# A change to a kernel

A Trainium2 kernel in raw Bass. Each change is traced through the code before it is run; then its result is given, and at the end why.

## The kernel

This version passes the check below. Parts that the changes do not touch are left out, as marked.

~~~python
import itertools
from contextlib import ExitStack
import concourse.bass as bass
from concourse import mybir
P = 128
D = 128
B = 2
N = 512
NT = B * N // P
TB = N // P
C = 96
S = 154
SC = S // 2
S1 = P
S2 = S - S1
H = 16
HD0 = D // H
HD = 64
INNER = H * HD
FF = 4 * D
EPS = 1e-5
NPAIR = B * H // 2
PAIRS = H // 2
# ... lines 24 to 29 stand in the diff
ACT = mybir.ActivationFunctionType
AX = mybir.AxisListType.X
COL = dict(bq0=0, bk0=4, nq0=8, nk0=9, ln_g=10, ln_b=11, b1=12, g1=16, c1=17, g2=18, c2=19, g3=20, c3=21, bp=22, low=30, bv0=31)
NCOL = 32
ROW = dict(bo0=0, b20=1, bo1=2, bo2=3, bf=4)
def build(nc, a, out):
    ctx = ExitStack()
    with ctx:
        def sb(name, shape, dt=F32):
            return ctx.enter_context(nc.sbuf_tensor(name, shape, dt))
        def sem(name):
            return ctx.enter_context(nc.semaphore(name))
        cols = sb("cols", [P, NCOL])
        rows = sb("rows", [P, len(ROW), D])
        ident = sb("ident", [P, P])
# ... lines 45 to 66 stand in the diff
        denw = sb("denw", [P, PAIRS // 2, 32])
        sel = sb("sel", [P, PAIRS, P], F32R)
        recw = sb("recw", [P, N], F32R)
        st6 = sb("st6", [P, TB, 6])
        mv = sb("mv", [P, TB, 2])
        rstd = sb("rstd", [P, TB, 1])
        work = sb("work", [P, 2, N])
        lnv = sb("lnv", [P, TB, 1])
        recs = work[:, 0, :]
        zeros = work[:, 0, 0:P]
        Rflat = R[:, :, :, :, :].rearrange("p a b c n -> p (a b c n)")
        Q0 = Rflat[:, 0:4 * B * N].rearrange("p (t n) -> p t n", t=4)
        K0 = Rflat[:, 4096:4096 + 4 * B * S].rearrange("p (t b k) -> p t b k", t=4, b=B)
# ... lines 80 to 89 stand in the diff
        wv0 = Vflat[0:C, 2624:2752]
        maxw0 = maxw[:, :, :, :].rearrange("p b t (a g f) -> p b t a g f", a=2, g=2)
        PT1 = PT[:, :, :, :].rearrange("p a (c h) n -> p a c h n", h=2)
        def whole0(n, half):
            k = n % 3
            at = 2752 + 2664 * half + 2 * N * k
            return Vflat[:, at:at + (2 * N if k < 2 else 4 * S)]
        ST = [ctx.enter_context(nc.psum_tensor(f"ST{i}", [P, 2, N], F32)) for i in range(2)]
        PV = ctx.enter_context(nc.psum_tensor("PV", [P, N], F32))
        DEN = ctx.enter_context(nc.psum_tensor("DEN", [P, N], F32))
        M = [ctx.enter_context(nc.psum_tensor(f"M{i}", [P, N], F32)) for i in range(2)]
        ld = {k: sem(f"ld_{k}") for k in ("xT0", "xT1", "wq0", "wk0", "ctxT", "wv0", "cols", "rows", "x", "ident", "wo0", "sel",
# ... lines 102 to 116 left out
        warm_set = sem("warm_set")
# ... lines 118 to 134 left out
        class Phase:
            def __init__(self, name, first, rows_of_chunk, chunks):
# ... lines 137 to 141 left out
                self.proj = sem(f"{name}_proj")
# ... lines 143 to 147 left out
                self.pv = sem(f"{name}_pv")
# ... lines 149 to 151 left out
        cross_att = Phase("cross", NPAIR, SC, 2)
        def pair(g):
            ph = self_att if g < NPAIR else cross_att
# ... lines 155 to 162 stand in the diff
        recw_done = sem("recw_done")
        spread_done = sem("spread_done")
        norm_done = sem("norm_done")
        o_done = [sem(f"o_done{i}") for i in range(3)]
        xc_done = [sem(f"xc_done{i}") for i in range(4)]
        t_done = [sem(f"t_done{i}") for i in range(4)]
        xn_done = [sem(f"xn_done{i}") for i in range(4)]
# ... lines 170 to 172 left out
        w2_done = sem("w2_done")
        w2_read = sem("w2_read")
        resid_done = sem("resid_done")
        v_done = [sem("v1_done"), sem("v2_done")]
        va_done = [sem("v1a_done"), sem("v2a_done")]
        wp_done = sem("wp_done")
        gate_done = sem("gate_done")
        glu_done = sem("glu_done")
        wf_done = sem("wf_done")
# ... lines 182 to 187 stand in the diff
        dve_step = sem("dve_step")
        pool_step = sem("pool_step")
        ring, side, max_bank, turn0_bank = {}, {}, [], {}
        def bank(key):
            return ST[ring[key]]
        def half_bank(key):
            return M[side[key]][:, :] if key in side else ST[ring[key]][:, 0, :]
# ... lines 195 to 221 left out
        def rows_of(b, half=None):
            return (TB * b, TB) if half is None else (TB * b + TB // 2 * half, TB // 2)
        def queries_of(half):
            return slice(N + HN * half, N + HN * (half + 1))
        block = ctx.enter_context(nc.Block())
        @block.tensor
        def _(pe):
# ... lines 229 to 237 left out
            def claim_m(freed=None, count=0):
# ... lines 239 to 241 left out
                if freed is None:
                    m_count[0] += 1
                    freed, count = m_free, m_count[0]
# ... lines 245 to 252 left out
            def loaded(*keys):
                for key in keys:
                    if key not in seen:
                        seen.add(key)
                        pe.wait_ge(ld[key], 16)
# ... lines 258 to 281 left out
            def values0():
# ... lines 283 to 285 left out
                for b in range(B):
                    k = b * S
                    pe.matmul(u[:, b * D:(b + 1) * D], ctxT[:, k:k + S1], wv0, start=True, stop=True)
                    for g in range(4):
                        at, w = slice(2 * D + 32 * b, 2 * D + 32 * b + 32), slice(32 * g, 32 * g + 32)
# ... lines 291 to 326 left out
            def scores0(n, *units):
                b, t = n // TB, n % TB
                q = slice(b * N, (b + 1) * N)
                for u in units:
                    if u == 0:
                        pe.wait_ge(less0, n + 1)
                    done = scores0_count(n, u)
                    if b == 0:
                        scores0_bank[n, u] = len(m_uses) % 2
                        claim_m(exp0_done, done)
                        dst = (M[scores0_bank[n, u]][:, :],)
                        heads = (u,) if u < 4 else ()
                    else:
                        s = claim(("s0", n, u), exp0_done, done)
                        dst = (s[:, 0, :], s[:, 1, :])
# ... lines 342 to 349 left out
            def weigh0(n, c):
# ... lines 351 to 359 left out
                if c == 0:
                    for g in range(4):
                        at = b * 512 + g * P + 32 * t
                        pe.matmul(half0_bank[t // 2][32 * g:32 * g + 32, :], V0all[:, at:at + 32], PT0[:, n % 2, g, :],
                                  start=(t % 2 == 0), stop=False)
                else:
                    if n == 0:
                        pe.wait_ge(v0_last, 5)
                    at = (b * TB + t) * P
                    pe.matmul(half0_bank[t // 2][:, :], V0last[:, at:at + P], PT0[:, n % 2, 4, :],
                              start=False, stop=(t % 2 == 1)).then_inc(pv0_done, 1)
            def to_queries0(b, s):
                pe.wait_ge(cp0_done, 2 * b + s + 1)
                u = claim(("n0", b, s), mul0_done, 2 * b + s + 1)
                for qt in range(TB):
                    at = b * N + qt * P
                    ins = pe.transpose(u[:, 0, qt * P:(qt + 1) * P], AT[:, 5 + s, at:at + P], ident[:, :])
                ins.then_inc(tn0_full, 1)
            def back0(b):
                pe.wait_ge(mul0_done, 2 * b + 2)
                u = claim_half(("b0", b), norm0_done, b + 1, b == 1)
                for qt in range(TB):
                    at = b * N + qt * P
                    ins = pe.transpose(u[:, qt * P:(qt + 1) * P], AT[:, 7, at:at + P], ident[:, :])
                ins.then_inc(back0_full, 1)
            def out0(b):
# ... lines 386 to 391 left out
                ins.then_inc(o_done[0], 1)
            def turn(n, b, among_maxima=True):
                pe.wait_ge(xc_done[n], b + 1)
# ... lines 395 to 398 left out
            def hidden(b):
                loaded("w1")
                pe.wait_ge(xn_done[0], b + 1)
# ... lines 402 to 412 left out
            def second(b):
# ... lines 414 to 430 left out
                ins.then_inc(w2_done, 1)
            pe.wait_ge(warm_set, 1)
# ... lines 433 to 503 left out
            weigh0(6, 1)
            scores0(7, 1)
# ... lines 506 to 532 stand in the diff
                    pe.wait_ge(ph.hi, i + 1)
                r = R[:, g % 3, 0]
                m = claim_m()
                for qt, at in ((c, 0),) if ph is self_att else ((2 * c, 0), (2 * c + 1, S)):
                    ins = pe.matmul(m[:, at:at + ph.NK], r[head(h), 0, qt * P:(qt + 1) * P], r[head(h), 1, 0:ph.NK],
# ... lines 538 to 571 left out
            def weigh(g, c):
# ... lines 573 to 575 left out
                if c == 0 and g in (0, PAIRS, NPAIR):
                    pe.wait_ge(va_done[g // NPAIR], 4 if g == NPAIR else TB * (b + 1))
                if c == 0 and g >= 1:
                    old, o = pair(g - 1)
                    pe.wait_ge(old.pvs, o + 1)
# ... lines 581 to 583 left out
                if c == ph.NC - 1:
                    ins.then_inc(ph.pv, 1)
            def denominators(g):
                ph, i = pair(g)
                j = i % PAIRS
                if j % 2 == 0:
                    return
                pe.wait_ge(ph.sum, i + 1)
# ... lines 592 to 605 stand in the diff
                        ins = pe.matmul(DEN[64 + 32 * h:96 + 32 * h, :], denw[0:SC, PAIRS // 2 - 1, :], PT1[0:SC, g % 2, c, h, :],
                                        start=False, stop=(c == 1))
                ins.then_inc(cross_att.den, 1)
            def spread_inverse(k, m, among_maxima=False):
                pe.wait_ge(recw_done, k + 1)
                done = 4 * k + m + 1
# ... lines 612 to 619 left out
            def attention_out(n, b):
# ... lines 621 to 628 left out
                ins.then_inc(o_done[n], 1)
            def gated(n):
                pe.wait_ge(xn_done[3], 1)
                if n == 0:
                    pe.wait_ge(m_free, m_count[0])
                elif n == 1:
                    claim(("wp", n), glu_done, n + 1)
                elif n == 2:
                    pe.wait_ge(glu_done, 1)
# ... lines 638 to 646 stand in the diff
                for v in range(2):
                    for w in range(2):
                        ins = pe.matmul(u[:, v, HN * w:HN * (w + 1)], sel[:, 4 * k + 2 * v + w, :],
                                        recw[:, HN * half:HN * (half + 1)], start=True, stop=True)
                ins.then_inc(spread_done, 1)
            def out_last(half):
                pe.wait_ge(norm_done, 12 + 2 * (half + 1))
                pe.wait_ge(glu_done, 3)
                for t in range(TB // 2):
                    at = N + HN * half + t * P
                    for j in range(PAIRS):
                        ins = pe.matmul(M[half][:, t * P:(t + 1) * P], AT[:, j, at:at + P], Wo[:, j, :],
                                        start=(j == 0), stop=(j == PAIRS - 1))
                ins.then_inc(o_done[2], 1)
            def turn_last(half):
                pe.wait_ge(xc_done[3], half + 2)
                first, count = rows_of(1, half)
                for t in range(count):
                    ins = pe.transpose(M[half][:, t * P:(t + 1) * P], XC[:, first + t, :], ident[:, :])
# ... lines 666 to 677 stand in the diff
                    at = (first + t) * P
                    for m in range(4):
                        ins = pe.matmul(dst[:, t * P:(t + 1) * P], AT[:, m, at:at + P], wf[:, m, :], start=(m == 0), stop=(m == 3))
                ins.then_inc(wf_done, 1)
            def start_attention():
# ... lines 683 to 689 stand in the diff
                    if c in (1, 2):
                        to_queries0(1, c - 1)
                pe.wait_ge(consts_set, 1)
                turn_pair(0)
            def all_scores(g):
                ph, i = pair(g)
# ... lines 696 to 738 left out
            def attention():
                start_attention()
                for g in range(NG - 1):
# ... lines 742 to 749 left out
                    for c in range(pair(g)[0].units):
                        weigh(g, c)
                    if g == 21:
# ... lines 753 to 759 stand in the diff
            last_denominators()
            for n in range(1, 4):
# ... lines 762 to 778 left out
        def _(sp):
            def load(key, dst, src):
                sp.dma_start(dst, src).then_inc(ld[key], 16)
            load("xT0", xnT[:, 0:N], a["xT"][:, 0:N])
            load("wq0", wq0, a["wq0"])
            load("ctxT", ctxT[:, 0:B * S], a["ctxT"])
            load("wk0", wk0, a["wk0"])
            load("cols", cols[:, :], a["cols"])
            load("xT1", xnT[:, N:2 * N], a["xT"][:, N:2 * N])
# ... lines 788 to 809 stand in the diff
            stores = (rows_of(0), rows_of(1, 0), rows_of(1, 1))
            for k, (first, count) in enumerate(stores):
                sp.wait_ge(y_done, k + 1)
                b, t = first // TB, first % TB
                sp.dma_start(y[:, b, t:t + count], X[:, first:first + count, :]).then_inc(stored, 16)
            sp.wait_ge(stored, 16 * len(stores))
        @block.gpsimd
        def _(pool):
            steps = [0]
            def link(ins):
                steps[0] += 1
                ins.then_inc(pool_step, 1)
                pool.wait_ge(pool_step, steps[0])
            pool.memset(ctxT[:, B * S:B * S + 8], 0.0).then_inc(pad_zero, 1)
# ... lines 824 to 837 left out
            pool.memset(V0last, 0.0).then_inc(v0_last, 1)
            pool.wait_ge(ld["sel"], 16)
            pool.tensor_copy(sel[:, :, :].rearrange("p j m -> p (j m)"), selflat).then_inc(consts_set, 1)
            pool.wait_ge(consts_set, 1)
            def diagonal0(b):
                pool.wait_ge(split_done[b], 3)
                for g in range(4):
                    r = slice(32 * g, 32 * g + 32)
                    pool.tensor_copy(K0d[b][r, :, 32 * g:32 * g + S2], K0[r, :, b, S1:S]).then_inc(k0d_done, 1)
# ... lines 847 to 857 left out
            pool.wait_ge(k0d_zero, B)
            diagonal0(0)
            for n in range(3, 6):
# ... lines 861 to 863 left out
                dst = split_parts(n)[0]
                w = S if n % 3 == 2 else N
                pool.tensor_tensor(dst, whole0(n, 1).rearrange("p (t k) -> p t k", k=w),
                                   whole0(n, 0).rearrange("p (t k) -> p t k", k=w), ALU.add).then_inc(split_done[1], 1)
            diagonal0(1)
            pool.wait_ge(ld["x"], 16)
            pool.wait_ge(ld["rows"], 16)
# ... lines 871 to 876 stand in the diff
                pool.tensor_tensor(x, x, O[:, TB * b:TB * (b + 1), :], ALU.add).then_inc(resid_done, 1)
            add_first(0)
            def add_bias(n, name, b, half=None):
                if n == 1:
                    pool.wait_ge(xc_done[1], b + 1)
                first, count = rows_of(b, half)
                for t in range(first, first + count):
                    ins = pool.tensor_tensor(X[:, t, :], X[:, t, :], rows[:, ROW[name], :], ALU.add)
                ins.then_inc(bias_done[n], 1)
            def normal(n, b, src):
# ... lines 887 to 892 left out
                for t in range(TB):
                    ins = pool.tensor_scalar(XC[:, TB * b + t, :], src[:, TB * b + t, :], mv[:, t, 0:1], rstd[:, t, 0:1],
                                             ALU.subtract, ALU.mult)
                ins.then_inc(xc_done[n], 1)
            add_bias(1, "bo1", 0)
            for g in range(NG):
                ph, i = pair(g)
# ... lines 900 to 905 stand in the diff
                if g in (13, 21):
                    normal(2, g // 8 - 1, X)
# ... lines 908 to 920 stand in the diff
                    pool.wait_ge(ph.exp, ph.units * i + c + 1)
                    ins = pool.tensor_tensor(s, s, p[:, c], ALU.add)
                ins.then_inc(ph.sum, 1)
                if g == 14:
                    pool.wait_ge(xc_done[2], 1)
                    add_bias(2, "bo2", 0)
                if g == 21:
                    pool.wait_ge(xc_done[2], 2)
                    add_bias(2, "bo2", 1)
                if g == 29:
                    pool.wait_ge(xc_done[3], 1)
                    add_bias(3, "bf", 0)
            for half in range(2):
                pool.wait_ge(xc_done[3], half + 2)
                add_bias(3, "bf", 1, half)
        @block.scalar
        def _(act):
            steps = [0]
            def link(ins):
                steps[0] += 1
                ins.then_inc(act_step, 1)
                act.wait_ge(act_step, steps[0])
            exp_ln = "natural_log_exp_and_others"
            act.preload_act_table_set(exp_ln)
            act.wait_ge(ld["cols"], 16)
            def whole(n):
# ... lines 947 to 950 left out
                dst = whole0(n, 0)
                for t in (2 * k,) if n < 2 else (2 * k, 2 * k + 1) if k < 2 else range(4):
                    w, at, bias = (N, t % 2, COL["bq0"] + t) if k < 2 else (S, t, COL["bk0"] + t)
                    ins = act.activation(dst[:, at * w:(at + 1) * w], proj0_bank(n, t), ACT.Identity, bias=cols[:, bias:bias + 1])
                ins.then_inc(full_done, 1)
            def lead0(n):
                k = n % 3
                dst = whole0(n, 0)
# ... lines 959 to 961 left out
                lead = whole0(n, 1).bitcast(F32R)
# ... lines 963 to 968 left out
            def exponentials0(n, *units):
                for u in units:
# ... lines 971 to 975 left out
                    elif u < 2:
                        ins = act.activation(PT0[:, n % 2, 2 * u:2 * u + 2, :], bank(("s0", n, u))[:, :, :], ACT.Exp,
                                             scale=HD0 ** -0.5)
# ... lines 979 to 981 left out
            def values0():
# ... lines 983 to 985 left out
                for b in range(B):
                    act.activation(V0cells[:, 8 * b:8 * b + 8, ::3, 0:HD0],
                                   u[:, b * D:(b + 1) * D].rearrange("p (k t e) -> p k t e", t=2, e=HD0), ACT.Copy)
                    at = 2 * D + 32 * b
# ... lines 990 to 992 left out
            def copy_half0(b, s):
                act.wait_ge(pv0_done, TB * b + 2 * s + 2)
                act.activation(AT[:, 5 + s, b * N:(b + 1) * N], half0_bank[s][:, :], ACT.Copy).then_inc(cp0_done, 1)
            def values_bias0(b):
                act.wait_ge(back0_full, b + 1)
                act.activation(AT[:, 4, b * N:(b + 1) * N], half_bank(("b0", b)), ACT.Identity,
                               bias=cols[:, COL["bv0"]:COL["bv0"] + 1]).then_inc(norm0_done, 1)
            def gelus(b):
                for n in (2 * b, 2 * b + 1):
                    act.wait_ge(w1_done, n + 1)
                    for mm in range(2):
                        m = 2 * (n % 2) + mm
                        act.activation(AT[:, m, b * N:(b + 1) * N], bank(("w1", n))[:, mm, :], ACT.Gelu,
                                       bias=cols[:, COL["b1"] + m:COL["b1"] + m + 1]).then_inc(gelu_done, 1)
                act.preload_act_table_set(exp_ln)
            def root(n, b):
                act.wait_ge(var_done[n], b + 1)
                link(act.activation(lnv[:, :, :], mv[:, :, 1:2], ACT.Ln))
                act.activation(rstd[:, :, :], lnv[:, :, :], ACT.Exp, scale=-0.5).then_inc(rs_done[n], 1)
            def scale_features(n, b):
# ... lines 1013 to 1019 stand in the diff
                act.wait_ge(v_done[n], t + 1)
                if among_maxima:
                    for v in range(2):
                        ins = act.activation(V[0:r, t, N * v:N * (v + 1)], half_bank(("v", n, t, v))[0:r], ACT.Copy)
                else:
                    ins = act.activation(V[0:r, t, :].rearrange("p (u n) -> p u n", u=2), bank(("v", n, t))[0:r], ACT.Copy)
                ins.then_inc(va_done[n], 1)
            def leading(g):
                ph, i = pair(g)
                act.wait_ge(ph.proj, i + 1)
# ... lines 1030 to 1036 left out
            def maxima_rows(g):
                act.wait_ge(t_full, g + 1)
                act.activation(mrows[:, g % 2, :], bank(("turn", g))[:, 0, :], ACT.Copy).then_inc(mrow_set, 1)
            def exponentials(g, c):
                ph, i = pair(g)
                act.wait_ge(ph.st, ph.units * i + c + 1)
                if g >= 2 and c == 0:
                    old, o = pair(g - 2)
                    act.wait_ge(old.pv, o + 1)
                    act.wait_ge(old.sum, o + 1)
                act.activation(PT1[0:ph.KC, g % 2, c], bank(("st", g, c))[0:ph.KC, :, :],
                               ACT.Exp, scale=HD ** -0.5).then_inc(ph.exp, 1)
            def weighted(g):
                ph, i = pair(g)
                act.wait_ge(ph.pv, i + 1)
                b, j = i // PAIRS, i % PAIRS
                act.activation(AT[:, j, b * N:(b + 1) * N], PV[:, :], ACT.Copy).then_inc(ph.pvs, 1)
            def inverse_guess(k):
                act.wait_ge((self_att, cross_att)[k // B].den, PAIRS // 2 * (k % B + 1))
# ... lines 1056 to 1058 left out
                act.activation(work[:, 0, :], work[:, 1, :], ACT.Exp, scale=-1.0).then_inc(guess_done, 1)
            def attention():
# ... lines 1061 to 1066 left out
                for g in range(NG):
# ... lines 1068 to 1093 left out
                    if g == 5:
                        scale_features(1, 1)
                    if g in (6, 7):
# ... lines 1097 to 1102 stand in the diff
                        scale_features(2, 0)
                    if g == 28:
                        root(3, 0)
            def gate(n):
                act.wait_ge(wp_done, n + 1)
                act.activation(PT[:, 0, 4 + n, :], gated_bank(n)[0], ACT.Gelu,
                               bias=cols[:, COL["bp"] + 4 + n:COL["bp"] + 5 + n]).then_inc(gate_done, 1)
            def root_last(half):
                s = rows_of(0, half)[0]
                s = slice(s, s + TB // 2)
                act.wait_ge(var_done[3], half + 2)
                link(act.activation(lnv[:, s, :], mv[:, s, 1:2], ACT.Ln))
# ... lines 1115 to 1122 stand in the diff
                    m = 2 * k + w
                    act.activation(PT[:, 1, 4 + m, HN * half:HN * (half + 1)], bank(("wpl", half, k))[:, 0, HN * w:HN * (w + 1)],
                                   ACT.Gelu, bias=cols[:, COL["bp"] + 4 + m:COL["bp"] + 5 + m]).then_inc(gate_done, 1)
            for n in range(3):
                whole(n)
# ... lines 1128 to 1169 left out
        def _(dve):
            steps, ring = [0], [0]
            def link(ins):
                steps[0] += 1
                ins.then_inc(dve_step, 1)
                dve.wait_ge(dve_step, steps[0])
# ... lines 1176 to 1182 left out
            dve.memset(work[:, :, :], 0.0).then_inc(warm_set, 1)
            dve.wait_ge(ld["cols"], 16)
# ... lines 1185 to 1189 left out
            def split0(n):
                dve.wait_ge(half_done, n + 1)
                dst, w, mask = split_parts(n)
                k = S if n == 2 else N
                lead, full = (whole0(n, half).rearrange("p (t k) -> p t k", k=k) for half in (1, 0))
                dve.scalar_tensor_tensor(dst, lead, cols[:, mask:mask + 1], full, ALU.mult, ALU.add).then_inc(split_done[0], 1)
# ... lines 1196 to 1213 left out
            def less_maxima0(n):
# ... lines 1215 to 1217 left out
                turned = bank(("turn0", n))[:, 0, :] if wide0(n) else M[turn0_bank[n]][:, :]
                dve.tensor_tensor(q, turned, q.bitcast(F32), ALU.add).then_inc(less0, 1)
            def normalise0(b, s):
# ... lines 1221 to 1226 left out
                dst = AT[:, 7, b * N:(b + 1) * N].rearrange("p (k t e) -> p k t e", t=4, e=HD0)[:, :, 2 * s:2 * s + 2, :]
# ... lines 1228 to 1230 left out
            def statistics(n, src, b, part=None):
                first, count = rows_of(b, part)
# ... lines 1233 to 1241 left out
            def layernorm(n, src, b, part=None):
                first, count = rows_of(b, part)
                s = first % TB
                v, r, k = mv[:, s:s + count, 1:2], rstd[:, s:s + count, :], lnv[:, s:s + count, :]
                dve.wait_ge(rs_done[n], b + 1 + (part or 0))
# ... lines 1247 to 1253 left out
                ins.then_inc(xc_done[n], 1)
# ... lines 1255 to 1258 left out
            def first_out(b):
                dve.wait_ge(o_done[0], b + 1)
# ... lines 1261 to 1266 left out
            def second_out(b):
                dve.wait_ge(w2_done, b + 1)
                dve.wait_ge(resid_done, b + 1)
# ... lines 1270 to 1286 left out
            dve.wait_ge(ld["rows"], 16)
            first_out(0)
            less_maxima0(5)
            layernorm(0, O, 0)
            maxima0(6, 0, 1, 2, 3, 4, 5, 6, 7)
            less_maxima0(6)
            maxima0(7, 0, 1, 2, 3, 4, 5, 6, 7)
# ... lines 1294 to 1299 stand in the diff
                u = bank(("proj", g))
                r = R[:, g % 3]
                if ph.NK == N:
                    ins = dve.tensor_tensor(r[:, 1], u[:, :, :], r[:, 0].bitcast(F32), ALU.subtract)
                else:
                    dve.tensor_tensor(r[:, 1, 0], u[:, 0, :], r[:, 0, 0].bitcast(F32), ALU.subtract)
                    ins = dve.tensor_tensor(r[:, 1, 1, 0:ph.NK], u[:, 1, 0:ph.NK], r[:, 0, 1, 0:ph.NK].bitcast(F32),
# ... lines 1307 to 1317 left out
            def inverse(k):
                dve.wait_ge(guess_done, k + 1)
                dve.tensor_tensor(work[:, 1, :], DEN[:, :], work[:, 0, :], ALU.mult).then_inc(rec_done, 1)
# ... lines 1321 to 1326 left out
            def normalise(k, m, among_maxima=False):
                ph, b = (self_att, cross_att)[k // B], k % B
                dve.wait_ge(spread_done, 4 * k + m + 1)
                dve.wait_ge(ph.pvs, PAIRS * b + 2 * m + 2)
# ... lines 1331 to 1337 left out
            def residual(n, b):
                dve.wait_ge(o_done[n], b + 1)
                dve.wait_ge(bias_done[n], b + 1)
                x = X[:, half(b), :]
                dve.tensor_tensor(x, tiles(half_bank(("o", n, b))), x, ALU.add).then_inc(o_read[n], 1)
# ... lines 1343 to 1348 stand in the diff
                for c in range(1, TB):
                    maxima(0, c)
                    if c >= 2:
                        normalise0(1, c - 2)
                for g in range(NG):
                    if g + 1 < NG:
                        for k in maxima_units(g + 1):
# ... lines 1356 to 1361 stand in the diff
                        trailing(g + 2)
                    if g in (17, 25):
                        inverse(g // 8 - 1)
                    if g in SPREADS and SPREADS[g][1] is not None:
                        normalise(g // 8 - 1, SPREADS[g][1], True)
                    if g == 1:
# ... lines 1368 to 1373 stand in the diff
                    if g in (12, 20):
                        residual(1, g // 8 - 1)
                    if g == 28:
                        residual(2, 0)
            def glu(n):
                dve.wait_ge(gate_done, n + 1)
                dve.scalar_tensor_tensor(AT[:, n, 0:N], gated_bank(n)[1], cols[:, COL["bp"] + n:COL["bp"] + n + 1], PT[:, 0, 4 + n, :],
                                         ALU.add, ALU.mult).then_inc(glu_done, 1)
            def normalise_last(half, k):
                dve.wait_ge(spread_done, 12 + 2 * half + k + 1)
                dve.wait_ge(cross_att.pvs, NPAIR)
# ... lines 1385 to 1387 left out
            def add_rows(x, dst, count, done):
                dve.tensor_tensor(x, dst.rearrange("p (t d) -> p t d", t=count), x, ALU.add).then_inc(done, 1)
            def residual_last(half):
                dve.wait_ge(o_done[2], half + 2)
                dve.wait_ge(bias_done[2], 2)
                first, count = rows_of(1, half)
# ... lines 1394 to 1415 left out
                    normalise_last(half, k)
            glu(3)
# ... lines 1418 to 1424 stand in the diff
            for half in range(2):
                final(half + 1, bank(("wf", half))[:, 0, :], *rows_of(1, half))
def kernel(**inputs):
# ... lines 1428 to 1440 left out
    cols = np.zeros((P, NCOL), x.dtype)
# ... lines 1442 to 1448 left out
    for key, name in (("ln_g", "L0_xattn_ln_g"), ("ln_b", "L0_xattn_ln_b"), ("g1", "L1_xattn_g1"), ("c1", "L1_xattn_b1"),
                      ("g2", "L1_xattn_g2"), ("c2", "L1_xattn_b2"), ("g3", "L1_xattn_g3"), ("c3", "L1_xattn_b3")):
# ... lines 1451 to 1482 left out
~~~

## The check

Each version is built for the chip and then run in the instruction-level simulator with its race detector on. The run must end, and the outputs must be finite and agree with the reference within bounds. A version can fail by a data race, a semaphore race, a deadlock, NaN or inf, wrong values, a read of memory that it has not written, or a refusal by the build. The simulator fills memory that was never written with NaN and refuses most reads of bytes that still belong to an earlier tile. The race detector takes semaphore waits and drains, with what follows from them, as order. Queue order serves between TensorE's matmuls and transposes, except in the row-tile case below; on another engine it does not order a compute instruction's write after an earlier compute instruction's read, whatever the distance. It also counts as data races, when nothing orders them, two engines on one PSUM bank and 32-partition quadrant, reads included; two matmuls from different row tiles of one tiling mode into one bank and quadrant; and two Pool instructions in which different Q7 cores both read or both write the same 16 partitions, the cores being counted from each operand's start partition. A wait on an engine's compute instruction covers its earlier compute instructions. Most reads of SBUF or PSUM bytes last written under another tensor's name are refused, padding included.

## Change 1, to the kernel above

~~~diff
--- before.py
+++ after.py
@@ -24,6 +24,7 @@
 NG = 2 * NPAIR
 HN = N // 2
 HOLD0 = 2
+NS = 3
 F32 = mybir.dt.float32
 F32R = mybir.dt.float32r
 ALU = mybir.AluOpType
@@ -45,22 +46,19 @@
         inv0 = sb("inv0", [P, 2, 32])
         ctxT = sb("ctxT", [C, B * S + 8])
         X = sb("X", [P, NT, D])
-        O = sb("O", [P, NT, D])
-        XC = sb("XC", [P, NT, D])
         xnT = sb("xnT", [P, B * N])
-        Wq = sb("Wq", [D, INNER])
-        Wk = sb("Wk", [D, INNER])
-        Wv = sb("Wv", [D, INNER])
+        xh = sb("xh", [P, B * N], F32R)
+        xl = sb("xl", [P, B * N], F32R)
+        Wq = sb("Wq", [D, 2, INNER], F32R)
+        Wk = sb("Wk", [D, 2, INNER], F32R)
+        Wv = sb("Wv", [D, 2, INNER], F32R)
         Wo = sb("Wo", [P, PAIRS, D])
-        w1 = sb("w1", [D, FF])
-        w2 = sb("w2", [P, 4, D])
-        wp = sb("wp", [D, 2 * FF])
-        wf = sb("wf", [P, 4, D])
+        w12 = sb("w12", [P, 2 * FF])
         R = sb("R", [P, 3, 2, 2, N], F32R)
         PT = sb("PT", [P, 2, 8, N])
         V = sb("V", [P, NT, INNER])
         AT = sb("AT", [P, 8, B * N])
-        psums = sb("psums", [P, 4, 2, N])
+        psums = sb("psums", [P, NS, 2, N])
         maxw = sb("maxw", [P, 2, TB, P])
         mrows = sb("mrows", [P, 2, N], F32R)
         onesr = sb("onesr", [P, P], F32R)
@@ -80,10 +78,19 @@
         K0d = [v.rearrange("p (t k) -> p t k", t=4) for v in (Rflat[:, 5328:5328 + 4 * P], recw[:, :])]
         PT0 = PT[:, :, 0:5, :]
         selflat = psums[:, 0, :, :].rearrange("p h n -> p (h n)")
-        wo0 = psums[:, 3, 1, 0:D]
+        wo0 = work[:, 1, N // 2:N // 2 + D]
+        O = psums[:, 2, :, :].rearrange("p h (t d) -> p (h t) d", d=D)
+        XC = xnT[:, :].rearrange("p (t d) -> p t d", d=D)
+        w1 = w12[:, 0:FF]
+        w2 = w12[:, FF:2 * FF].rearrange("p (m d) -> p m d", m=4)
+        Wv2 = w12[0:C, :]
+        Wk2 = w12[0:C, :]
+        wp = V[:, TB, :]
+        wf = V[:, TB + 1, 0:FF].rearrange("p (m d) -> p m d", m=4)
+        whole1 = PT[:, 0, 5:7, :], PT[:, 1, 5:7, :], PT[:, :, 7, :]
         Vflat = V[:, :, :].rearrange("p t n -> p (t n)")
         V0all = Vflat[:, 0:1280]
-        V0last = PT[:, 0, 5:7, :].rearrange("p c n -> p (c n)")
+        V0last = O.rearrange("p t d -> p (t d)")
         V0cells = V0all.rearrange("p (k u w) -> p k u w", u=4, w=16)
         wq0 = Vflat[:, 1600:2112].rearrange("p (t n) -> p t n", t=4)
         wk0 = Vflat[0:C, 2112:2624].rearrange("p (t n) -> p t n", t=4)
@@ -155,8 +162,8 @@
             return ph, g - ph.first
         def maxima_units(g):
             return range(TB if g < NPAIR else 2)
-        VALUES = {6: (0, TB), 7: (0, TB + 2), 9: (1, 0), 10: (1, 1), 12: (1, 2), 13: (1, 3)}
-        SPREADS = {9: (None, 0), 10: (None, 1), 11: (2, 3), 18: (None, 0), 19: (1, 2), 20: (3, None),
+        VALUES = {6: (0, TB), 7: (0, TB + 2), 8: (1, 0), 9: (1, 1), 10: (1, 2), 11: (1, 3)}
+        SPREADS = {9: (None, 0), 10: (None, 1), 11: (None, 2), 12: (3, None), 18: (None, 0), 19: (1, 2), 20: (3, None),
                    26: (None, 0), 27: (1, 2), 28: (3, None)}
         guess_done = sem("guess_done")
         rec_done = sem("rec_done")
@@ -182,6 +189,10 @@
         y_done = sem("y_done")
         stored = sem("stored")
         var_done = [sem(f"var_done{i}") for i in range(4)]
+        split_w = {k: sem(f"split_{k}") for k in ("q1", "k1", "v1", "q2", "wp")}
+        high_w = {k: sem(f"high_{k}") for k in ("q2", "wp")}
+        full_done1 = [sem(f"xfull{i}_done") for i in range(3)]
+        xl_done = [sem(f"xl{i}_done") for i in range(3)]
         rs_done = [sem(f"rs_done{i}") for i in range(4)]
         bias_done = [sem(f"bias_done{i}") for i in range(4)]
         act_step = sem("act_step")
@@ -506,27 +517,50 @@
             turn(1, 0, False)
             weigh0(7, 0)
             scores0(7, 2)
+            def three(dst, stationary, moving):
+                for n, (v, w) in enumerate(((0, 0), (1, 0), (0, 1))):
+                    ins = pe.matmul(dst, stationary[v], moving[w], start=(n == 0), stop=(n == 2))
+                return ins
             def values(n, t, among_maxima=False):
-                r, src, w = (P, xnT, Wv) if n == 0 else (SC, ctxT, Wv[0:C, :])
+                r = P if n == 0 else SC
+                if n == 0:
+                    pe.wait_ge(split_w["v1"], 1)
+                    pe.wait_ge(xl_done[0], t // TB + 1)
                 if among_maxima:
                     u = [claim_half(("v", n, t, v), va_done[n], t + 1, True) for v in range(2)]
                 else:
                     both = claim(("v", n, t), va_done[n], t + 1)
                     u = both[:, 0, :], both[:, 1, :]
+                k = slice(t * r, (t + 1) * r)
                 for v in range(2):
-                    ins = pe.matmul(u[v][0:r], src[:, t * r:(t + 1) * r], w[:, v * N:(v + 1) * N], start=True, stop=True)
+                    c = slice(v * N, (v + 1) * N)
+                    if n == 0:
+                        ins = three(u[v], (xh[:, k], xl[:, k]), (Wv[:, 0, c], Wv[:, 1, c]))
+                    else:
+                        ins = pe.matmul(u[v][0:r], ctxT[:, k], Wv2[:, c], start=True, stop=True)
                 ins.then_inc(v_done[n], 1)
             def project(g):
                 ph, i = pair(g)
-                wk, src = (Wk, xnT) if ph is self_att else (Wk[0:C, :], ctxT)
                 b, j = i // PAIRS, i % PAIRS
                 if j == 0:
-                    loaded(*(("wq1", "wk1") if ph is self_att else ("wq2", "wk2")))
+                    if ph is self_att:
+                        pe.wait_ge(split_w["q1"], 1)
+                        pe.wait_ge(split_w["k1"], 1)
+                    else:
+                        pe.wait_ge(split_w["q2"], 1)
+                        loaded("wk2")
                     pe.wait_ge(xn_done[1 if ph is self_att else 2], b + 1)
+                    pe.wait_ge(xl_done[0 if ph is self_att else 1], b + 1)
                 u = claim(("proj", g), ph.lo, i + 1)
-                pe.matmul(u[:, 0, :], Wq[:, j * P:(j + 1) * P], xnT[:, b * N:(b + 1) * N], start=True, stop=True)
-                pe.matmul(u[:, 1, 0:ph.NK], wk[:, j * P:(j + 1) * P], src[:, b * ph.NK:(b + 1) * ph.NK],
-                          start=True, stop=True).then_inc(ph.proj, 1)
+                k, n = slice(j * P, (j + 1) * P), slice(b * N, (b + 1) * N)
+                x = xh[:, n], xl[:, n]
+                wq = Wq if ph is self_att else Wv
+                three(u[:, 0, :], (wq[:, 0, k], wq[:, 1, k]), x)
+                if ph is self_att:
+                    ins = three(u[:, 1, :], (Wk[:, 0, k], Wk[:, 1, k]), x)
+                else:
+                    ins = pe.matmul(u[:, 1, 0:S], Wk2[:, k], ctxT[:, b * S:(b + 1) * S], start=True, stop=True)
+                ins.then_inc(ph.proj, 1)
             def head_max(g, c, h):
                 ph, i = pair(g)
                 if c == 0 and h == 0:
@@ -592,14 +626,14 @@
                 if j == 1 and g >= PAIRS:
                     pe.wait_ge(rec_done, g // PAIRS)
                 for q in range(4):
-                    ins = pe.matmul(DEN[32 * q:32 * q + 32, :], denw[0:ph.KC, j // 2, :], psums[0:ph.KC, (g - 1 + q // 2) % 4, q % 2, :],
+                    ins = pe.matmul(DEN[32 * q:32 * q + 32, :], denw[0:ph.KC, j // 2, :], psums[0:ph.KC, (g - 1 + q // 2) % NS, q % 2, :],
                                     start=(j == 1), stop=(j == PAIRS - 1))
                 ins.then_inc(ph.den, 1)
             def last_denominators():
                 g = NG - 1
                 pe.wait_ge(cross_att.sum, NPAIR - 1)
                 for q in range(2):
-                    pe.matmul(DEN[32 * q:32 * q + 32, :], denw[0:SC, PAIRS // 2 - 1, :], psums[0:SC, (g - 1) % 4, q, :],
+                    pe.matmul(DEN[32 * q:32 * q + 32, :], denw[0:SC, PAIRS // 2 - 1, :], psums[0:SC, (g - 1) % NS, q, :],
                               start=False, stop=True)
                 for c in range(2):
                     for h in range(2):
@@ -638,9 +672,14 @@
                 else:
                     pe.wait_ge(cross_att.pvs, NPAIR)
                     pe.wait_ge(rec_done, 2 * B)
+                pe.wait_ge(split_w["wp"], 1)
+                pe.wait_ge(xl_done[2], 1)
                 u = gated_bank(n)
-                pe.matmul(u[0], wp[:, FF + n * P:FF + (n + 1) * P], xnT[:, 0:N], start=True, stop=True)
-                pe.matmul(u[1], wp[:, n * P:(n + 1) * P], xnT[:, 0:N], start=True, stop=True).then_inc(wp_done, 1)
+                x = xh[:, 0:N], xl[:, 0:N]
+                for v in range(2):
+                    k = slice(FF * (1 - v) + n * P, FF * (1 - v) + (n + 1) * P)
+                    ins = three(u[v], (Wk[:, 0, k], Wk[:, 1, k]), x)
+                ins.then_inc(wp_done, 1)
             def spread_last(half, k):
                 pe.wait_ge(recw_done, 2 * B)
                 u = claim(("bcl", half, k), norm_done, 12 + 2 * half + k + 1)
@@ -666,12 +705,13 @@
                 ins.then_inc(t_done[3], 1)
             def gated_last(half, k):
                 pe.wait_ge(xn_done[3], half + 2)
+                pe.wait_ge(xl_done[2], half + 2)
                 u = claim(("wpl", half, k), glu_done, TB + 4 * half + 2 * (k + 1))
                 for v in range(2):
                     for w in range(2):
                         at = (FF if v == 0 else 0) + (2 * k + w) * P
-                        ins = pe.matmul(u[:, v, HN * w:HN * (w + 1)], wp[:, at:at + P], xnT[:, queries_of(half)],
-                                        start=True, stop=True)
+                        ins = three(u[:, v, HN * w:HN * (w + 1)], (Wk[:, 0, at:at + P], Wk[:, 1, at:at + P]),
+                                    (xh[:, queries_of(half)], xl[:, queries_of(half)]))
                 ins.then_inc(wp_done, 1)
             def last_product(dst, first, count):
                 for t in range(count):
@@ -683,7 +723,6 @@
                 project(0)
                 weigh0(7, 1)
                 project(1)
-                loaded("wv1")
                 for c in range(TB):
                     scores_max(0, c)
                     values(0, c)
@@ -753,7 +792,7 @@
                         turn(2, 1, False)
                 all_scores(NG - 1)
             attention()
-            loaded("wp", "wf")
+            loaded("wf")
             gated(0)
             weigh(NG - 1, 0)
             weigh(NG - 1, 1)
@@ -788,22 +827,24 @@
             load("wv0", wv0, a["wv0"])
             load("rows", rows[:, :, :], a["rows"])
             load("ident", ident[:, :], a["ident"])
-            load("wo0", wo0, a["wo0"])
+            sp.wait_ge(warm_set, 1)
+            load("wo0", wo0, a["wo0"].rearrange("p o d -> p (o d)"))
             load("sel", selflat, a["sel"])
             load("x", X[:, :, :], a["x"].rearrange("b (t p) d -> p (b t) d", p=P))
-            load("w1", w1[:, :], a["w1"])
-            load("w2", w2[:, :, :], a["w2"].rearrange("(m p) d -> p m d", p=P))
-            load("wv1", Wv[:, :], a["wv1"])
-            load("wq1", Wq[:, :], a["wq1"])
-            load("wk1", Wk[:, :], a["wk1"])
+            load("w1", w1, a["w1"])
+            load("w2", w2, a["w2"].rearrange("(m p) d -> p m d", p=P))
+            for k, key in enumerate(("wq1", "wk1", "wv1")):
+                load(key, whole1[k], a[key].rearrange("p (a n) -> p a n", a=2))
             load("wo1", Wo[:, :, :], a["wo1"].rearrange("(j p) d -> p j d", p=P))
-            load("wp", wp[:, :], a["wp"])
-            load("wf", wf[:, :, :], a["wf"].rearrange("(m p) d -> p m d", p=P))
-            sp.wait_ge(v_done[0], NT)
-            load("wv2", Wv[0:C, :], a["wv2"])
-            sp.wait_ge(self_att.proj, NPAIR)
-            load("wq2", Wq[:, :], a["wq2"])
-            load("wk2", Wk[0:C, :], a["wk2"])
+            sp.wait_ge(w2_done, B)
+            load("wv2", Wv2, a["wv2"])
+            sp.wait_ge(v_done[1], TB)
+            load("wq2", w12[:, :], a["wq2"])
+            sp.wait_ge(split_w["q2"], 1)
+            load("wk2", Wk2, a["wk2"])
+            sp.wait_ge(self_att.pv, NPAIR)
+            load("wp", wp, a["wp"])
+            load("wf", wf, a["wf"].rearrange("(m p) d -> p m d", p=P))
             sp.wait_ge(o_done[1], B)
             load("wo2", Wo[:, :, :], a["wo2"].rearrange("(j p) d -> p j d", p=P))
             y = out.rearrange("b (t p) d -> p b t d", p=P)
@@ -871,6 +912,14 @@
             for t in range(NT):
                 ins = pool.tensor_tensor(X[:, t, :], X[:, t, :], rows[:, ROW["b20"], :], ALU.add)
             link(ins)
+            def split_weights(key, w, whole):
+                pool.wait_ge(ld["w" + key], 16)
+                lead, trail = (w[:, k, :].rearrange("p (a n) -> p a n", a=2) for k in range(2))
+                link(pool.tensor_copy(lead, whole))
+                pool.tensor_tensor(trail, whole, lead.bitcast(F32), ALU.subtract).then_inc(split_w[key], 1)
+            for k, key in enumerate(("q1", "k1", "v1")):
+                split_weights(key, (Wq, Wk, Wv)[k], whole1[k])
+                pool.wait_ge(split_w[key], 1)
             def add_first(b):
                 pool.wait_ge(o_read[0], b + 1)
                 x = X[:, TB * b:TB * (b + 1), :]
@@ -900,6 +949,8 @@
                 if g == 2:
                     normal(0, 1, O)
                     add_first(1)
+                    pool.wait_ge(xc_done[0], B)
+                    pool.wait_ge(resid_done, B)
                 if g == 5:
                     normal(1, 1, X)
                     add_bias(1, "bo1", 1)
@@ -908,13 +959,11 @@
                 if g == 29:
                     normal(3, 0, X)
                 p = PT1[0:ph.KC, g % 2]
-                s = psums[0:ph.KC, g % 4]
+                s = psums[0:ph.KC, g % NS]
                 pool.wait_ge(ph.exp, ph.units * i + 2)
-                if g >= 4:
-                    old, o = pair(g - 4)
+                if g >= NS:
+                    old, o = pair(g - NS)
                     pool.wait_ge(old.den, o // 2 + 1)
-                elif g == 3:
-                    pool.wait_ge(o_done[0], B)
                 ins = pool.tensor_tensor(s, p[:, 0], p[:, 1], ALU.add)
                 for c in range(2, ph.NC):
                     link(ins)
@@ -1013,7 +1062,11 @@
                 g, c = ((COL["ln_g"], COL["ln_b"]), (COL["g1"], COL["c1"]), (COL["g2"], COL["c2"]), (COL["g3"], COL["c3"]))[n]
                 turned = half_bank(("t", n, b))
                 act.wait_ge(t_done[n], b + 1)
-                act.activation(xnT[:, b * N:(b + 1) * N], turned, ACT.Identity,
+                k = slice(b * N, (b + 1) * N)
+                if n > 0:
+                    act.activation(xnT[:, k], turned, ACT.Identity,
+                                   scale=cols[:, g:g + 1], bias=cols[:, c:c + 1]).then_inc(full_done1[n - 1], 1)
+                act.activation(xnT[:, k] if n == 0 else xh[:, k], turned, ACT.Identity,
                                scale=cols[:, g:g + 1], bias=cols[:, c:c + 1]).then_inc(xn_done[n], 1)
             def values(n, t, among_maxima=False):
                 r = P if n == 0 else SC
@@ -1097,6 +1150,10 @@
                         values(0, VALUES[g][1] + 1, True)
                     if g in (8, 16, 24):
                         inverse_guess(g // 8 - 1)
+                    if g == 12:
+                        leading_weights("q2", Wv, w12[:, :])
+                    if g == 23:
+                        leading_weights("wp", Wk, wp)
                     if g in (12, 20):
                         root(2, g // 8 - 1)
                     if g == 13:
@@ -1115,8 +1172,13 @@
                 act.activation(rstd[:, s, :], lnv[:, s, :], ACT.Exp, scale=-0.5).then_inc(rs_done[3], 1)
             def scale_last(half):
                 act.wait_ge(t_done[3], half + 2)
-                act.activation(xnT[:, queries_of(half)], M[half][:, 0:HN], ACT.Identity, scale=cols[:, COL["g3"]:COL["g3"] + 1],
-                               bias=cols[:, COL["c3"]:COL["c3"] + 1]).then_inc(xn_done[3], 1)
+                for dst, done in ((xnT[:, queries_of(half)], full_done1[2]), (xh[:, queries_of(half)], xn_done[3])):
+                    act.activation(dst, M[half][:, 0:HN], ACT.Identity, scale=cols[:, COL["g3"]:COL["g3"] + 1],
+                                   bias=cols[:, COL["c3"]:COL["c3"] + 1]).then_inc(done, 1)
+            def leading_weights(key, dst, whole):
+                act.wait_ge(ld["wq2" if key == "q2" else "wp"], 16)
+                act.wait_ge(*((v_done[0], NT) if key == "q2" else (self_att.proj, NPAIR)))
+                act.activation(dst[:, 0, :], whole, ACT.Copy).then_inc(high_w[key], 1)
             def gates_last(half, k):
                 act.wait_ge(wp_done, TB + 2 * half + k + 1)
                 for w in range(2):
@@ -1294,6 +1356,15 @@
             second_out(0)
             less_maxima0(7)
             layernorm(1, X, 0)
+            def trailing_features(n, b, part=None):
+                count = b + 1 + (part or 0)
+                dve.wait_ge(full_done1[n - 1], count)
+                dve.wait_ge(xn_done[n], count)
+                k = slice(b * N, (b + 1) * N) if part is None else queries_of(part)
+                dve.tensor_tensor(xl[:, k], xnT[:, k], xh[:, k].bitcast(F32), ALU.subtract).then_inc(xl_done[n - 1], 1)
+            def trailing_weights(key, dst, whole):
+                dve.wait_ge(high_w[key], 1)
+                dve.tensor_tensor(dst[:, 1, :], whole, dst[:, 0, :].bitcast(F32), ALU.subtract).then_inc(split_w[key], 1)
             def trailing(g):
                 ph, i = pair(g)
                 dve.wait_ge(ph.hi, i + 1)
@@ -1343,6 +1414,7 @@
                 dve.wait_ge(o_read[n], b + 1)
                 statistics(n + 1, X, b)
             def attention():
+                trailing_features(1, 0)
                 trailing(0)
                 maxima(0, 0)
                 trailing(1)
@@ -1356,6 +1428,10 @@
                             maxima(g + 1, k)
                     if g in (18, 26):
                         inverse_split(g // 8 - 1)
+                    if g == 22:
+                        trailing_features(2, 1)
+                    if g == 30:
+                        trailing_features(3, 0)
                     if g in SPREADS and SPREADS[g][0] is not None:
                         normalise(g // 8 - 1, SPREADS[g][0])
                     if g + 2 < NG:
@@ -1368,6 +1444,14 @@
                         first_out(1)
                     if g == 4:
                         second_out(1)
+                    if g == 5:
+                        trailing_features(1, 1)
+                    if g == 13:
+                        trailing_features(2, 0)
+                    if g == 12:
+                        trailing_weights("q2", Wv, w12[:, :])
+                    if g == 23:
+                        trailing_weights("wp", Wk, wp)
                     if g == 8:
                         inverse(0)
                         inverse_split(0)
@@ -1418,7 +1502,9 @@
             for half in range(2):
                 residual_last(half)
                 layernorm(3, X, 1, half)
+            trailing_features(3, 1, 0)
             final(0, PV, *rows_of(0))
+            trailing_features(3, 1, 1)
             for half in range(2):
                 for k in range(2):
                     glus_last(half, k)
~~~

### Trace

**Step 1. The hunks, in order.**
- NS=3 sets the number of psums slots.
- Buffers: O and XC lose their own memory; xh, xl and w12 are added; Wq, Wk and Wv become two-part F32R; psums goes from 4 slots to 3.
- Views: wo0 in work; O and V0last in psums slot 2; XC in xnT; w1, w2, Wv2 and Wk2 in w12; wp and wf in V tiles 4 and 5; whole1 in PT slots 5..7.
- VALUES and SPREADS are rescheduled.
- New semaphores: split_w, high_w, full_done1, xl_done.
- PE: `three`, values, project, gated and gated_last use split operands; `loaded("wv1")` goes.
- SP: new load order and waits.
- Pool: split_weights, extra waits at g==2, slot g % NS.
- ACT: two writes per scale, and leading_weights.
- DVE: trailing_features and trailing_weights.

**Step 2. SBUF bytes per partition.**
- cols 128 + rows 2560 + ident 512 + inv0 256 + ctxT 1264 = 4720.
- X, xnT, xh and xl add 16384: 21104.
- Wq, Wk and Wv add 24576: 45680. Wo and w12 add 8192: 53872.
- R adds 24576: 78448. PT, V and AT add 98304: 176752.
- psums adds 12288: 189040. maxw and mrows add 8192: 197232.
- onesr, denw, sel and recw add 7168: 204400. The small statistics add 160 and work adds 4096: 208656.

The Trainium skill's SBUF page leaves about 208 KiB after the DMA scratch. About 4,100 bytes remain, so it fits.

**Step 3. Does O in psums[:,2] collide with V0last or the sums?** O tiles 0..3 are columns 0..511, and V0last for b=0 uses `at = (b * TB + t) * P`, the same columns. `first_out` waits `o_done[0], b + 1`, a PE increment after weigh0 of that batch, so V0last is dead by then. The b=1 half is written at g==1 after out0(1), hence after weigh0(7,1). Pool writes slot 2 at g=2. Before it stand `pool.wait_ge(xc_done[0], B)`, one increment from DVE's layernorm(0,O,0) and one from Pool's normal(0,1), and `pool.wait_ge(resid_done, B)`, both add_first calls. Every printed reader of O is covered.

**Step 4. Three psums slots.** Pool at g=3 waits pair(0).den ≥ 1, which denominators(1) gives from sums 0 and 1. At g=5 it waits den ≥ 2, which needs sum 3, already issued. At g=11 it waits pair(8).den ≥ 5, from denominators(9). That needs rec_done ≥ 1, from DVE iteration 8. At g=31 it waits pair(28).den ≥ 7, from denominators(29). No sum waits on itself; the PE lines that place denominators are left out.

**Step 5. XC in xnT.** Tile t is columns 128t. PE transposes XC, ACT waits t_done, then overwrites the same columns. When is XC rewritten? For (1,0), layernorm follows second_out's `w2_done` wait, past hidden(0). For (2,0), Pool at g==13 follows rs_done, from ACT's root, from DVE's statistics at g==12, which come after trailing_features(1,0). For (3,1), DVE rewrites what it read itself at g==22, and queue order would not serve. However, rs_done[3] comes from ACT, which waits var_done[3] from a later DVE instruction, so the semaphores give the order.

**Step 6. xh and xl.** ACT writes xh for (2,0) after t_done[2], which PE raises after self projections 0..7 and values(0,0..3). DVE writes xl after xn_done[2], so the same chain covers its PE readers. For (3,0), t_done[3] follows the cross projections. Counts: full_done1[2] and xn_done[3] reach 1, 2 and 3; trailing_features waits b+1+part, giving 1, 2 and 3. PSUM is read twice by ACT, and xn_done sits on the second read.

**Step 7. whole1 in PT slots 5..7.** These are overwritten by exponentials(0, c), c=2 and 3. Those need scores that PE issues after values(0,0), which waits `split_w["v1"]`, while project(0) waits q1 and k1. The copy and subtract in Pool are linked, so all reads end first. Pool operands are SBUF, with F32R outputs and a bitcast read.

**Step 8. w12.** SP trips: wv2 after w2_done ≥ 2; wq2 after v_done[1] ≥ 4, reached at g=11; wk2 after split_w["q2"], which DVE raises after ACT's high_w. Is there a circle at g=12? ACT waits wq2, SP waits PE's values(1,3) of g=11, and ACT's leading_weights precedes root(2,0). DVE's trailing_weights precedes its residual(1,0). The cycle does not form. Wv is free because ACT waits v_done[0] ≥ 8.

**Step 9. V.** values(1,0) now runs at g=8 and overwrites V tile 0, whose readers weigh(0..7) precede it on PE; ACT waits v_done[1]. wp and wf land in tiles 4 and 5 after `self_att.pv, NPAIR`, the last reader of batch 1. Cross values use tiles 0..3 only. Wk is rewritten at g==23 after self_att.proj ≥ 16. The call to `loaded("wv2")` is in left-out lines.

**Step 10. Matmul groups.** `three` runs start, middle, stop. In gated_last two groups share a bank but run one after the other, so a cleared bit of a finished group does no harm. All operands are F32R pairs. Wv2 and Wk2 stay fp32 with fp32 ctxT on 96 rows. The dropped product is trail times trail, which is small.

**Step 11. wo0.** SP waits warm_set, so the zero fill cannot overwrite the load. inverse_guess touches work only after den ≥ 4, long past out0(1). Whether warm-up matmuls read work[:,1,256:384] is in left-out lines. The new `rearrange("p o d -> p (o d)")` needs a three-dimensional input; the old call gave it plainly to a two-dimensional view, and the host shape is left out. This stays a build risk.

**Step 12. New DVE blocks.** At g==5 and g==13 trailing_features stands at the end of the iteration. The readers are project(8), values(0,4) and project(16), in later PE trips if project(g+2) belongs to trip g. At g==22 it comes after maxima(23) and before trailing(24). If PE issued project(24) ahead of scores_max(23), PE would wait xl_done[1] while DVE waited PE. That order is left out; DVE's own order, maxima(g+1) then trailing(g+2), fits scores first. trailing_features(3,1,0) before final(0) needs only scale_last(0), which does not need final(0).

**Step 13. Weighing.** No printed line gives a certain fault. The riskiest new access is XC over xnT, closed by the var_done to rs_done chain after each trailing_features. What remains is the g==22 order and the rank of wo0's input, both unseen. The forecast is a pass, with moderate doubt.

Verdict before the run: it passes the check (chance of passing: 66 in 100).

### Result

The version passed the check. It also gave the right result on a Trainium2 chip.

## Why change 1 passed

A near version failed with a data race:

~~~text
RaceCondition: Single-core race (core 0)
WRITE(psums) without proper synchronization with prior op READ(psums) which is Pool instruction #75, but this WRITE is only synchronized with Pool instructions through #74.
Prior Instruction I-3490 :  PL TensorScalarPtr wait:S[pool_step]>=24 out=[dt.float32@xnT_set+512:[[1024, 128], [1, 128]]] in=[dt.float32@psums_set+2560:[[3072, 128], [1, 128]], dt.float32@mv_set:[[8, 128], [1, 1]], dt.float32@rstd_set:[[4, 128], [1, 1]]] op0=AluOpType.subtract reverse0=False op1=AluOpType.mult reverse1=False apply_transpose=False is_tensor_scalar_addr=False is_scalar_tensor_tensor=False is_tensor_tensor_scan=False negate_second_output=False 
[cut]
~~~

From that version to this one:

~~~diff
--- before.py
+++ after.py
@@ -950,4 +950,6 @@
                     normal(0, 1, O)
                     add_first(1)
+                    pool.wait_ge(xc_done[0], B)
+                    pool.wait_ge(resid_done, B)
                 if g == 5:
                     normal(1, 1, X)
@@ -1149,12 +1151,12 @@
                     if g in (8, 16, 24):
                         inverse_guess(g // 8 - 1)
+                    if g == 12:
+                        leading_weights("q2", Wv, w12[:, :])
+                    if g == 23:
+                        leading_weights("wp", Wk, wp)
                     if g in (12, 20):
                         root(2, g // 8 - 1)
                     if g == 13:
                         scale_features(2, 0)
-                    if g == 12:
-                        leading_weights("q2", Wv, w12[:, :])
-                    if g == 23:
-                        leading_weights("wp", Wk, wp)
                     if g == 28:
                         root(3, 0)
~~~

The tightest spot is `O`, now a view of psums slot 2, which Pool overwrites with its own sum at g == 2. In that trip Pool first runs `normal(0, 1, O)` and `add_first(1)`, both reading `O` tiles 4 to 7, and then writes `s = psums[0:ph.KC, g % NS]` with g % 3 = 2.

What keeps it right is `pool.wait_ge(xc_done[0], B)` with `pool.wait_ge(resid_done, B)`. The last `XC` write of `normal` raises the first semaphore to 2, and the second call of `add_first` raises the other to 2. A wait on a compute instruction covers that engine's earlier compute instructions, so every Pool read of `O` has ended before the sum.

The near version lacks both waits. The diff also moves ACT's `leading_weights` ahead of `root`. The message does not concern that hunk: by reading, the old order at g == 12 closes the circle that step 8 rules out, since `root(2, 0)` waits for DVE statistics that follow `trailing_weights`, which waits for `leading_weights`. The message names the read I-3490, at psums offset 2560 = 2 × 1024 + 512, which is `O` tile 4, with output at xnT + 512, `XC` tile 4: the first trip of `normal(0, 1, O)`. The message text is cut before the writer. In the printed code the first write to those bytes after this read is the g == 2 sum, and the message says that the write is synchronized only through Pool #74 while the read is #75.

The deciding rule is the check's: outside TensorE, queue order does not order a compute instruction's write after an earlier compute instruction's read. The GPSIMD page says that consecutive Pool instructions are no barrier between cores. Whether the near version would harm a chip was not run.

The trace in hindsight. One clause of step 7 is wrong: it names only `exponentials(0, c)` as overwriting `whole1`, but the parts in `PT[:, 1]` are overwritten by `exponentials(1, c)`, which come later on ACT, so its conclusion stands. Step 3 decided it: it named both waits, attributed the increments correctly and closed the overwrite of `O` that the near version got wrong. Step 13 ranked `XC` over `xnT` as riskier; the near run points at psums instead. Step 2's total recounts to 208656 bytes with about 4,100 left.

The pass settles for the simulator the build doubt over `a["wo0"].rearrange("p o d -> p (o d)")`, the doubt over warm-up reads of `work` in step 11, and the g == 22 order of step 12. Steps 4, 6, 7, 9, 11 and 12 leaned partly on left-out PE lines for where projections, turns, scores and denominators stand.

To carry over. When a buffer becomes a view of a rotating slot, list the same engine's own last reads of the old contents before the first write of that slot, and look for a semaphore wait on those reads; on Pool, queue order does not satisfy this check.
